# A change to a kernel

A Trainium2 kernel in raw Bass for eight cores. Each change is traced through the code before it is run; then its result is given, and at the end why.

## The inputs

From the reference program:

~~~python
kernel_name = 'mk_prb_d1_jaxref_1024_f3efc2'
def setup_inputs(seed: int = 0):
    np.random.seed(seed)
    _w = jnp.asarray
    def _L0_attn_setup():
        import jax, jax.numpy as jnp
        import numpy as np
        NUM_HEADS = 16
        DIM = 1024
        HARMONICS = 32
        B, L = (2, 2048)
        def holo_linear(x, basis, phase, amp):
            resonance = jnp.einsum('bli,hi->blh', x, basis)
            w = amp * jnp.cos(phase)
            return jnp.einsum('blh,oh->blo', resonance, w)
        key = jax.random.key(seed)
        ks = jax.random.split(key, 13)
        two_pi = 2.0 * np.pi
        def make_proj(k0, k1):
            basis = jax.random.normal(k0, (HARMONICS, DIM), dtype=jnp.float32)
            basis = basis / jnp.linalg.norm(basis, axis=1, keepdims=True)
            phase = jax.random.normal(k1, (DIM, HARMONICS), dtype=jnp.float32) * two_pi
            amp = jnp.ones((DIM, HARMONICS), dtype=jnp.float32) / HARMONICS
            return (basis, phase, amp)
        x = jax.random.normal(ks[0], (B, L, DIM), dtype=jnp.float32)
        bq, pq, aq = make_proj(ks[1], ks[2])
        bk, pk, ak = make_proj(ks[3], ks[4])
        bv, pv, av = make_proj(ks[5], ks[6])
        bo, po, ao = make_proj(ks[7], ks[8])
        return {'x': x, 'basis_q': bq, 'phase_q': pq, 'amp_q': aq, 'basis_k': bk, 'phase_k': pk, 'amp_k': ak, 'basis_v': bv, 'phase_v': pv, 'amp_v': av, 'basis_o': bo, 'phase_o': po, 'amp_o': ao}
    _L0_attn_in = _L0_attn_setup()
    def _L0_ffn_setup():
        import jax, jax.numpy as jnp
        import numpy as np
        B, S, D = (1, 2048, 1024)
        E, K, F = (8, 2, 1408)
        NS = 2
        SCALE = 2.5
        def _swiglu_mlp(x, wg, wu, wd):
            return jax.nn.silu(x @ wg) * (x @ wu) @ wd
        key = jax.random.key(seed)
        ks = jax.random.split(key, 8)
        s = 0.02
        return {'hidden_states': jax.random.normal(ks[0], (B, S, D), jnp.float32), 'gate_w': jax.random.normal(ks[1], (E, D), jnp.float32) * s, 'w_gate': jax.random.normal(ks[2], (E, D, F), jnp.float32) * s, 'w_up': jax.random.normal(ks[3], (E, D, F), jnp.float32) * s, 'w_down': jax.random.normal(ks[4], (E, F, D), jnp.float32) * s, 'sw_gate': jax.random.normal(ks[5], (D, F * NS), jnp.float32) * s, 'sw_up': jax.random.normal(ks[6], (D, F * NS), jnp.float32) * s, 'sw_down': jax.random.normal(ks[7], (F * NS, D), jnp.float32) * s}
    _L0_ffn_in = _L0_ffn_setup()
    _d = {
        "L0_attn_x": _L0_attn_in["x"],
        "L0_attn_basis_q": _L0_attn_in["basis_q"],
        "L0_attn_phase_q": _L0_attn_in["phase_q"],
        "L0_attn_amp_q": _L0_attn_in["amp_q"],
        "L0_attn_basis_k": _L0_attn_in["basis_k"],
        "L0_attn_phase_k": _L0_attn_in["phase_k"],
        "L0_attn_amp_k": _L0_attn_in["amp_k"],
        "L0_attn_basis_v": _L0_attn_in["basis_v"],
        "L0_attn_phase_v": _L0_attn_in["phase_v"],
        "L0_attn_amp_v": _L0_attn_in["amp_v"],
        "L0_attn_basis_o": _L0_attn_in["basis_o"],
        "L0_attn_phase_o": _L0_attn_in["phase_o"],
        "L0_attn_amp_o": _L0_attn_in["amp_o"],
        "L0_ffn_gate_w": _L0_ffn_in["gate_w"],
        "L0_ffn_w_gate": _L0_ffn_in["w_gate"],
        "L0_ffn_w_up": _L0_ffn_in["w_up"],
        "L0_ffn_w_down": _L0_ffn_in["w_down"],
        "L0_ffn_sw_gate": _L0_ffn_in["sw_gate"],
        "L0_ffn_sw_up": _L0_ffn_in["sw_up"],
        "L0_ffn_sw_down": _L0_ffn_in["sw_down"],
    }
    _x0 = _d["L0_attn_x"]
    _d["L0_attn_x"] = jax.random.normal(jax.random.fold_in(jax.random.key(seed), 1), (8, 2048, 1024), dtype=_x0.dtype)
    del _x0
    return _d
~~~

## The kernel

This version passes the check below. Parts that the changes do not touch are left out, as marked.

~~~python
import numpy as np
from contextlib import ExitStack
import concourse.bass as bass
import concourse.mybir as mybir
from concourse.bass_utils import run_bass_kernel_spmd
F32 = mybir.dt.float32
BF16 = mybir.dt.bfloat16
I32 = mybir.dt.int32
AF = mybir.ActivationFunctionType
ALU = mybir.AluOpType
AX = mybir.AxisListType.X
T = 2048
D = 1024
NC8 = 8
NT = 16
NTG = 4
NHEAD = 16
HARM = 32
E = 8
NFM = 11
# ... lines 21 to 26 left out
TWO_PI = 6.283185307179586
HALF_PI = 1.5707963267948966
INV_2PI = 1.0 / TWO_PI
PI_LO = 3.1415925
# ... lines 31 to 37 left out
CASTS = [(1, 4), (1, 5)] + [(e, j) for e in range(DIRECT, E) for j in range(WPIECES)]
SECOND = ((0, 1), (2, 3))
NG = NHEAD // 4
KEYS = [(qb, g, kc) for qb in range(NTG) for g in range(NG) for kc in range(NT)]
NKEY = len(KEYS)
NSTEP = 2 * NKEY
NUNIT = NFS * NTG
# ... lines 45 to 53 left out
def step_of(q):
    return min(s for s in range(NSTEP) if blocks_done(s) > q)
def units_at(s, part):
# ... lines 57 to 67 stand in the diff
    "dxa", "dxb", "t_dn", "v_o", "doa", "dob",
    "t_g", "t_u", "t_gt", "t_x0", "t_x1", "t_y", "a_si", "a_x0", "a_x1", "a_y",
    "v_g", "v_gt", "v_y", "d_g00", "d_g01", "d_g1", "d_g2", "g_scd",
# ... lines 71 to 73 left out
def build_nc():
    nc = bass.Bass("TRN2", target_bir_lowering=False)
    x_h = nc.dram_tensor("x", [T, D], F32, kind="ExternalInput")
    par_h = nc.dram_tensor("par", [128, NPAR], F32, kind="ExternalInput")
    w_gate_h = nc.dram_tensor("w_gate", [E, D, 1408], F32, kind="ExternalInput")
    w_up_h = nc.dram_tensor("w_up", [E, D, 1408], F32, kind="ExternalInput")
    w_down_h = nc.dram_tensor("w_down", [E, 1408, D], F32, kind="ExternalInput")
    sw_gate_h = nc.dram_tensor("sw_gate", [D, 2816], F32, kind="ExternalInput")
    sw_up_h = nc.dram_tensor("sw_up", [D, 2816], F32, kind="ExternalInput")
    sw_down_h = nc.dram_tensor("sw_down", [2816, D], F32, kind="ExternalInput")
    out_h = nc.dram_tensor("out", [T, D], F32, kind="ExternalOutput")
    xn_d = nc.dram_tensor("xn_d", [T, D], BF16, kind="Internal")
    wg_d = nc.dram_tensor("wg_d", [E, D, 1408], BF16, kind="Internal")
    wu_d = nc.dram_tensor("wu_d", [E, D, 1408], BF16, kind="Internal")
    wdn_d = nc.dram_tensor("wdn_d", [E, 1408, D], BF16, kind="Internal")
    def sb(name, shape, dtype, stack, side=None):
        if side is None:
            return stack.enter_context(nc.sbuf_tensor(name, shape, dtype))
        return stack.enter_context(nc.sbuf_tensor(name, shape, dtype, side=side))
    def pt(name, shape, dtype, stack):
        return stack.enter_context(nc.psum_tensor(name, shape, dtype))
    so = ExitStack()
    ident_bf = sb("ident_bf", [128, 128], BF16, so)
    ident_f = sb("ident_f", [128, 128], F32, so)
    onesrow = sb("onesrow", [1, 128], BF16, so)
    epsln = sb("epsln", [128, 1], F32, so)
    bias128 = sb("bias128", [128, 1], F32, so)
    triu = sb("triu", [128, 128], BF16, so)
    ones_sq = sb("ones_sq", [128, 128], BF16, so)
    ls_f = sb("ls_f", [128, MT * NV], F32, so)
    tok_f = sb("tok_f", [128, MT], F32, so)
    list_w = sb("list_w", [128, E * MT], F32, so)
    tok_idx = sb("tok_idx", [128, 128], I32, so)
    ntile = sb("ntile", [128, 8], I32, so)
# ... lines 108 to 114 stand in the diff
    w_bf = sb("w_bf", [128, 4 * 256], BF16, st1)
    w_am = sb("w_am", [32, 512], BF16, st1)
    basq = sb("basq", [128, NC8 * HARM], BF16, st1)
    bask4 = sb("bask4", [128, NC8 * 128], BF16, st1)
    baso4 = sb("baso4", [128, NC8 * 128], BF16, st1)
    rhs48 = sb("rhs48", [128, NC8 * 48], BF16, st1)
    par = sb("par_sb", [128, NPAR], F32, st1)
    iota2d = sb("iota2d", [128, 128], F32, st1)
# ... lines 123 to 132 stand in the diff
    mv = [sb(f"mv{b}", [128, 2], F32, st1) for b in range(2)]
    std = [sb(f"std{b}", [128, 1], F32, st1) for b in range(2)]
    rstd = [sb(f"rstd{b}", [128, 1], F32, st1) for b in range(2)]
    nbias = [sb(f"nbias{b}", [128, 1], F32, st1) for b in range(2)]
    resq = [sb(f"resq{b}", [HARM, 512], BF16, st1) for b in range(2)]
    colmax = sb("colmax", [128, 20], F32, st1)
# ... lines 139 to 145 stand in the diff
    mk1 = sb("mk1", [128, 128], F32, st1)
    mk2 = sb("mk2", [128, 128], F32, st1)
    idxB_all = sb("idxB_all", [128, 128], F32, st1)
# ... lines 149 to 170 left out
    p_th = [pt(f"p_th{b}", [128, 1024], BF16, st1p) for b in range(2)]
    p_tl = [pt(f"p_tl{b}", [128, 1024], BF16, st1p) for b in range(2)]
    p_q = [pt(f"p_q{b}", [128, 512], F32, st1p) for b in range(2)]
# ... lines 174 to 177 left out
    g_all = sb("g_all", [128, NFS * T], BF16, st_g)
    wd_a = sb("wd_a", [128, WDA * D], BF16, st_g)
    st_x = ExitStack()
    xnh_fm = sb("xnh_fm", [128, NC8 * T], BF16, st_x)
    st_x.close()
    wd_b = sb("wd_b", [128, (NFS - WDA) * D], BF16, st_g)
    sb("wd_rest", [128, NC8 * T - (NFS - WDA) * D], BF16, st_g)
# ... lines 185 to 188 left out
    qp = sb("qp", [128, NG * T], BF16, st_a)
# ... lines 190 to 298 left out
    def weight_piece(e, j):
        b = e % 2
        kind, dst, src = weight_rows(e, j, (w_gate_h, w_up_h, w_down_h) if (e, j) not in CASTS
                                     else (wg_d, wu_d, wdn_d))
        c0, c1 = dst
# ... lines 304 to 307 left out
    def weight_rows(e, j, tensors):
        kind = j // 2
        c0, c1 = ((0, 4), (4, 8), (0, 4), (4, 8), (0, 6), (6, NFM))[j]
# ... lines 311 to 315 left out
    def tensor_program(te, S):
# ... lines 317 to 360 left out
        def expert(e):
# ... lines 362 to 436 left out
            def short_tile():
# ... lines 438 to 465 left out
                for q, rows in ((0, 128), (1, 128), (2, 96)):
                    mm = te.transpose(p_gt[:, q * 128:q * 128 + rows],
                                      g_tm[k % 2][0:rows, q * 128:(q + 1) * 128],
                                      ident_bf[0:rows, 0:rows])
# ... lines 470 to 475 left out
                for f in range(NFM):
                    off = (f % 3) * 128 + 32 * (f // 3)
                    for h in range(4):
                        mm = te.matmul(p_y[0][32 * h:32 * h + 32, 0:256],
                                       gT[k % 2][:, off:off + SHORT],
                                       wed[b][:, f * D + h * 256:f * D + h * 256 + 256],
# ... lines 482 to 497 left out
            return tile, short_tile, rest
        counts = count_registers(te)
        far_tiles(te, counts, expert)
        def head_matrices():
            te.wait_ge(S["v_w"], 1)
            te.wait_ge(S["v_k"], 1)
            for half in range(2):
                if half == 1:
                    te.wait_ge(S["t_m"], 1)
                r0 = 64 * half
                for h in range(half, NHEAD, 2):
                    c = h // 2
                    te.matmul(p_q[0][0:32, h * 32:(h + 1) * 32],
                              w_bf[r0:r0 + 64, c * 32:(c + 1) * 32],
                              w_bf[r0:r0 + 64, 256 + c * 32:256 + (c + 1) * 32],
                              start=True, stop=True)
                for h in range(half, NHEAD, 2):
                    c, q = h // 2, 32 * (h % 4)
                    mm = te.matmul(p_q[1][q:q + 32, (h // 4) * 128:(h // 4 + 1) * 128],
                                   w_bf[r0:r0 + 64, 512 + c * 32:512 + (c + 1) * 32],
# ... lines 518 to 523 stand in the diff
            if i >= 2:
                te.wait_ge(S["v_lg"], i - 1)
            elif i == 0:
                te.wait_ge(S["v_params"], 1)
            for c in range(NC8):
                te.matmul(p_g8[i % 2][:, 0:48], xnh_fm[:, c * T + i * 128:c * T + i * 128 + 128],
                          rhs48[:, c * 48:(c + 1) * 48], start=(c == 0), stop=False)
            for c in range(NC8):
                mm = te.matmul(p_g8[i % 2][:, 0:8], xnl_t[i % 2][:, c * 128:(c + 1) * 128],
# ... lines 533 to 587 stand in the diff
            mm = te.transpose(p_g8[0][0:1, k * 128:(k + 1) * 128], cm2[:, k:k + 1], ident_f[:])
        mm.then_inc(S["t_cm"], 1)
        te.wait_ge(S["v_mval"], 1)
# ... lines 591 to 597 stand in the diff
            if s >= 2:
                te.wait_ge(S["a_exp"], s - 1)
            for j in range(2):
                r0 = 32 * (2 * pr + j)
                mm = te.matmul(p_s[pr][:, j * 512:(j + 1) * 512],
                               resk4[r0:r0 + 32, kc * 128:(kc + 1) * 128],
                               qp[r0:r0 + 32, g * T + qb * 512:g * T + qb * 512 + 512],
                               start=True, stop=True)
            mm.then_inc(S["t_st"], 1)
        def weighted_values(k):
# ... lines 608 to 611 left out
            for bank, lhs in ((p_pv[0], resv[:, kc * HARM:(kc + 1) * HARM]),
# ... lines 613 to 618 left out
        def gate_up_block(q):
            m, part = q // 4, q % 4
            f, tg = m // NTG, m % NTG
            b, f0 = (f // 2) % 2, (f % 2) * 128
            if part == 1 and m in LS_UNITS:
# ... lines 624 to 631 left out
            if part == 0:
# ... lines 633 to 664 left out
        for tg in range(NTG):
            if tg == 0:
                te.wait_ge(S["v_pv"], 2 * NTG * NG)
            else:
                te.wait_ge(S["a_ro"], tg)
            te.wait_ge(S["v_rn"], NG * (tg + 1))
# ... lines 671 to 705 left out
    def vector_program(v, S):
        own = 0
        def chain(inst):
            nonlocal own
            own += 1
            inst.then_inc(S["v_self"], 1)
        v.wait_ge(S["g_iota"], 1)
# ... lines 713 to 717 left out
        v.memset(ones_sq[:], 1.0).then_inc(S["v_const"], 1)
        def expert(e):
            k0 = e * MT
            def tile(t):
                k = k0 + t
                def glu(blk):
# ... lines 724 to 729 left out
                    v.scalar_tensor_tensor(g_tm[k % 2][:, f0:f0 + fn], silu[n % 2][:, 0:fn],
                                           list_w[:, k:k + 1],
                                           p_u[n % 2][:, 0:fn],
                                           ALU.mult, ALU.mult).then_inc(S["v_g"], 1)
# ... lines 734 to 751 left out
            def short_tile():
# ... lines 753 to 758 left out
                v.scalar_tensor_tensor(g_tm[k % 2][:, 0:384], silu[1][:, 0:384],
                                       w4[:, e:e + 1], p_u[1][:, 0:384],
                                       ALU.mult, ALU.mult).then_inc(S["v_g"], 3 * left)
# ... lines 762 to 779 left out
        def stats(i):
            b = i % 2
            v.wait_ge(S[f"dx{i % 4}"], 16 * (i // 4 + 1))
            chain(v.bn_stats(bst[b][:, 0:6], x_tm[i % 4][:, 0:512]))
            chain(v.bn_stats(bst[b][:, 6:12], x_tm[i % 4][:, 512:1024]))
            v.wait_ge(S["v_self"], own)
            v.bn_aggr(mv[b][:], bst[b][:]).then_inc(S["v_bn"], 1)
        def rstd_nbias(i):
            b = i % 2
            v.wait_ge(S["a_sd"], i + 1)
            if i >= 2:
                v.wait_ge(S["a_xn"], i - 1)
            chain(v.reciprocal(rstd[b][:], std[b][:]))
            v.wait_ge(S["v_self"], own)
            v.tensor_scalar(nbias[b][:], mv[b][:, 0:1], rstd[b][:], -1.0, ALU.mult,
# ... lines 795 to 822 stand in the diff
                            ALU.mult).then_inc(S["v_w"], 1)
# ... lines 824 to 843 stand in the diff
            v.tensor_copy(gt4[:], p_q[1][:, :]).then_inc(S["v_m"], 1)
        def logits_out(i):
            v.wait_ge(S["t_g8"], i + 1)
            v.tensor_reduce(lg_all[:, i * 8:(i + 1) * 8],
                            bass.AP(p_g8[i % 2], 0, [[512, 128], [1, 8], [8, 2]]), AX, ALU.add)
            v.tensor_copy(resv[:, i * HARM:(i + 1) * HARM],
                          p_g8[i % 2][:, 16:48]).then_inc(S["v_lg"], 1)
        def keys_out(tg):
            v.wait_ge(S["t_k"], tg + 1)
            v.tensor_copy(resk4[:, tg * 512:(tg + 1) * 512], p_q[0][:, :]).then_inc(S["v_k"], 1)
# ... lines 854 to 903 stand in the diff
        v.wait_ge(S["t_cm"], 1)
        chain(v.tensor_reduce(mrow[:, 0:2], p_g8[0][0:1, 0:256].rearrange("p (k t) -> p k t", k=2),
                              AX, ALU.max))
        v.wait_ge(S["v_self"], own)
        v.tensor_tensor(mval[:], mrow[:, 0:1], mrow[:, 1:2], ALU.mult).then_inc(S["v_mval"], 1)
        v.wait_ge(S["t_bb"], 1)
        v.tensor_single_scalar(bias128[:], p_g8[0][:, 256:257], -4.0,
                               ALU.mult).then_inc(S["v_bias"], 1)
# ... lines 912 to 916 left out
        def route_shift():
            v.wait_ge(S["v_lg"], NT)
            chain(v.tensor_reduce(m16[:], v3(lg_all), AX, ALU.max))
            v.wait_ge(S["v_self"], own)
            v.tensor_tensor(v3(s_all), v3(lg_all), b3(m16), ALU.subtract).then_inc(S["v_sub"], 1)
        def route_first():
            v.wait_ge(S["a_exps"], 1)
            chain(v.tensor_reduce(z16[:], v3(s_all), AX, ALU.add))
# ... lines 925 to 927 left out
            chain(v.tensor_tensor(v3(s_all), v3(s_all), b3(z16), ALU.mult))
            v.wait_ge(S["v_self"], own)
            chain(v.tensor_reduce(m16[:], v3(s_all), AX, ALU.max))
# ... lines 931 to 933 left out
            v.wait_ge(S["g_iota"], 2)
            chain(v.scalar_tensor_tensor(tmp_all[:], eq_all[:], -BIG, idxB_all[:],
                                         ALU.mult, ALU.add))
            v.wait_ge(S["v_self"], own)
            chain(v.tensor_reduce(a16[:], v3(tmp_all), AX, ALU.min))
# ... lines 939 to 941 left out
        def route_second():
            v.wait_ge(S["v_self"], own)
            chain(v.tensor_tensor(tmp_all[:], s_all[:], mk1[:], ALU.mult))
# ... lines 945 to 994 left out
        def route_pieces():
            v.wait_ge(S["g_iota"], 6)
# ... lines 997 to 1007 left out
        def route_slots():
            v.wait_ge(S["v_self"], own)
            v.wait_ge(S["g_iota"], 3)
# ... lines 1011 to 1043 left out
        def build_lists(e):
# ... lines 1045 to 1054 left out
            v.tensor_tensor(oh_v.ap().rearrange("p (i j v) -> p i j v", i=NT, j=MT),
# ... lines 1056 to 1058 left out
                            ALU.mult).then_inc(S["v_oh"], 1)
        def take_lists(e):
# ... lines 1061 to 1066 left out
            chain(v.scalar_tensor_tensor(tok_f[:], got[:, :, 1], 128.0, got[:, :, 0],
                                         ALU.mult, ALU.add))
            chain(v.tensor_tensor(w, got[:, :, 2], got[:, :, 3], ALU.add))
            v.wait_ge(S["v_self"], own)
            v.tensor_copy(tok_idx[:, e * MT:(e + 1) * MT], tok_f[:]).then_inc(S["v_idx"], 1)
            chain(v.tensor_tensor(w, w, got[:, :, 4], ALU.add))
        def swish(m):
# ... lines 1074 to 1077 left out
            v.scalar_tensor_tensor(hg[b][:], th[b][:], 1.0, p_f[0][:, :], ALU.add,
                                   ALU.mult).then_inc(S["v_h"], 1)
        def swiglu(m):
            b, f, tg = m % 2, m // NTG, m % NTG
            v.wait_ge(S["t_xu"], m + 1)
            v.wait_ge(S["v_h"], m + 1)
            v.scalar_tensor_tensor(
                bass.AP(g_all, (4 * tg * NFS + f) * 128, [[NFS * T, 128], [NFS * 128, 4], [1, 128]]),
                hg[b].ap().rearrange("p (i t) -> p i t", i=4), 0.5,
                p_f[1].ap().rearrange("p (i t) -> p i t", i=4), ALU.mult,
                ALU.mult).then_inc(S["v_gl"], 1)
# ... lines 1089 to 1094 left out
        def invert(n, part):
# ... lines 1096 to 1098 left out
            chain(v.reciprocal(rz[:, part * 128:part * 128 + 128],
                               z_sb[:, part * 128:part * 128 + 128]))
        def normalise(n):
            qb, g = n // NG, n % NG
            v.wait_ge(S["v_self"], own)
# ... lines 1104 to 1111 stand in the diff
                if k == 1:
                    take_group(n)
                elif 2 <= k < 6:
                    invert(n, k - 2)
                elif k == 6:
# ... lines 1117 to 1119 left out
            elif s == 2:
                route_first()
            elif s == 6:
                route_second()
            elif s == 10:
                route_counts()
            elif s == 14:
                route_weights()
            elif s == 18:
# ... lines 1129 to 1148 left out
        for i in range(NT):
# ... lines 1150 to 1153 left out
            v.wait_ge(S["t_dn"], i + 1)
            v.tensor_tensor(o4[b][:], x4[b][:], p_o[b][:, :], ALU.add).then_inc(S["v_o"], 1)
        load_counts(v, counts)
# ... lines 1157 to 1163 stand in the diff
                k = k0 + t
                if t == 0:
                    s.activation(mark_s[:, 4 * e:4 * e + 1], epsln[:], AF.Silu)
# ... lines 1167 to 1173 left out
                if t + 1 < MT:
# ... lines 1175 to 1177 left out
                    s.activation(xgT1[(t + 1) % 2][:], p_xt[:, :], AF.Copy).then_inc(S["a_x1"], 1)
                if t == 0 and e + 1 < E:
                    s.wait_ge(S["t_x0"], e + 2)
                    s.activation(xgT0[(e + 1) % 2][:], p_gt[:, :], AF.Copy).then_inc(S["a_x0"], 1)
# ... lines 1182 to 1184 left out
                elif e >= 1:
                    s.wait_ge(S["g_scd"], e)
                s.activation(y_sb[k % 2][:, 0:512], p_y[0][:, :], AF.Copy).then_inc(S["a_y"], 1)
            def short_tile():
# ... lines 1189 to 1191 left out
                s.activation(mark_s[:, 4 * e + 1:4 * e + 2], epsln[:],
# ... lines 1193 to 1199 left out
                for h in (0, 1):
                    cp = s.activation(y_sb[k % 2][0:32, h * 256:(h + 1) * 256],
                                      p_y[0][32 * h:32 * h + 32, 0:256], AF.Copy)
                cp.then_inc(S["a_y"], left)
            def rest(n, asked):
                left = MT - n
                if asked == n and left >= 1:
                    s.activation(mark_s[:, 4 * e + 1:4 * e + 2], epsln[:],
                                 AF.Copy).then_inc(S["a_si"], 3 * left)
                    s.activation(mark_s[:, 4 * e + 2:4 * e + 3], epsln[:],
                                 AF.Copy).then_inc(S["a_y"], left)
                if asked == n and left >= 2:
                    s.activation(mark_s[:, 4 * e + 3:4 * e + 4], epsln[:],
                                 AF.Copy).then_inc(S["a_x1"], left - 1)
            return tile, short_tile, rest
        counts = count_registers(s)
# ... lines 1216 to 1267 stand in the diff
            if k >= 4:
                s.wait_ge(S["t_pv"], k // 2 - 1)
            s.activation(p_sb[k % 4][:], p_s[k % 2][:, :], AF.Exp,
                         scale=0.125, bias=bias128[:]).then_inc(S["a_exp"], 1)
            if k == 1:
                s.wait_ge(S["v_sub"], 1)
                s.activation(s_all[:], s_all[:], AF.Exp).then_inc(S["a_exps"], 1)
            for m in units_at(k, 1):
# ... lines 1276 to 1278 left out
                s.activation(th[m % 2][:], p_f[0][:, :], AF.Tanh,
                             scale=0.5).then_inc(S["a_th"], 1)
        for tg in range(NTG):
            s.wait_ge(S["t_ro"], tg + 1)
            s.activation(reso4[:, tg * 512: tg * 512 + 512], p_pv[0][:, :],
                         AF.Copy).then_inc(S["a_ro"], 1)
# ... lines 1285 to 1287 left out
        s.activation(xgT0[0][:], p_gt[:, :], AF.Copy).then_inc(S["a_x0"], 1)
        for e in range(E):
            expert_tiles(s, e, counts[e], *expert(e))
    def gpsimd_program(g, S):
        g.iota(iota2d[:, :], [[1, 128]], channel_multiplier=-1,
               allow_small_or_imprecise_dtypes=True).then_inc(S["g_iota"], 1)
        g.iota(v3(idxB_all), [[0, 16], [1, 8]], base=int(BIG), channel_multiplier=0,
               allow_small_or_imprecise_dtypes=True).then_inc(S["g_iota"], 1)
        g.iota(v3(tokid), [[128, 16], [0, 8]], channel_multiplier=1,
               allow_small_or_imprecise_dtypes=True).then_inc(S["g_iota"], 1)
        val = vals.ap().rearrange("p (i e v) -> p i e v", i=NT, e=E)
        g.iota(val[:, :, :, 0], [[0, NT], [0, E]], channel_multiplier=1,
               allow_small_or_imprecise_dtypes=True).then_inc(S["g_iota"], 1)
        g.iota(val[:, :, :, 1], [[1, NT], [0, E]], channel_multiplier=0,
               allow_small_or_imprecise_dtypes=True).then_inc(S["g_iota"], 1)
        g.iota(iota_p[:, :], [[1, 128]], channel_multiplier=0,
               allow_small_or_imprecise_dtypes=True).then_inc(S["g_iota"], 1)
        def load_piece(e, j):
            dst, src = weight_piece(e, j)
            g.dma_start(dst, src).then_inc(S[f"dw{'gud'[j // 2]}{('_first', '_second')[e]}"], 16)
        def gather(dst, e, t, done):
            g.indirect_dma_start(dst[:, :], None, xn_d[:, :],
                                 bass.IndirectOffsetOnAxis(ap=slot_col(tok_idx, e, t), axis=0)
                                 ).then_inc(S[done], 16)
        def expert(e):
# ... lines 1313 to 1317 left out
            def tile(t):
# ... lines 1319 to 1337 left out
                g.indirect_dma_start(
                    out_h[:, :], bass.IndirectOffsetOnAxis(ap=slot_col(tok_idx, e, t), axis=0),
                    y_sb[k % 2][:, :], None, compute_op=ALU.add).then_inc(S[f"d_sc_{e}"], 16)
            def short_tile():
# ... lines 1342 to 1345 left out
                g.indirect_dma_start(
# ... lines 1347 to 1349 left out
                    compute_op=ALU.add).then_inc(S[f"d_sc_{e}"], 16)
# ... lines 1351 to 1373 left out
                            src[:, p * 256:(p + 1) * 256].rearrange("(c p) f -> p c f", p=128)
                            ).then_inc(S[f"dws{b}"], 16)
        def load_down(dst, f0, f1):
# ... lines 1377 to 1389 stand in the diff
            elif i == 9:
                load_pair(1)
        def cast_piece(n):
            e, j = CASTS[n]
            kind, _, src = weight_rows(e, j, (w_gate_h, w_up_h, w_down_h))
            _, _, dst = weight_rows(e, j, (wg_d, wu_d, wdn_d))
            g.dma_start(dst, src).then_inc(S["d_cast"], 16)
# ... lines 1397 to 1406 left out
        load_down(wd_b[:, 0:7 * D], WDA, WDA + 7)
        load_down(wd_b[:, 7 * D:14 * D], WDA + 7, NFS)
        g.wait_ge(S["v_rn"], NTG * NG)
        g.wait_ge(S["t_ro"], NTG)
        for j in range(4):
            load_piece(0, j)
        g.wait_ge(S["t_dn"], 4)
        for j in (4, 5):
# ... lines 1415 to 1422 stand in the diff
        gather(xg0[1], 1, 0, "d_g01")
        load_counts(g, counts)
# ... lines 1425 to 1427 left out
        gather(xgr[1], 0, 3, "d_gr1_0")
        gather(xgr[0], 0, 4, "d_gr0_0")
# ... lines 1430 to 1441 stand in the diff
                             ).then_inc(S[f"dx{i % 4}"], 16)
        sy.wait_ge(S["t_xu"], NUNIT)
        for i in range(2):
            sy.dma_start(x4[i][:, :], x_h[i * 128:(i + 1) * 128, :]
                         ).then_inc(S["dxa"] if i == 0 else S["dxb"], 16)
        for i in range(NT):
            b = i % 2
            sy.wait_ge(S["v_o"], i + 1)
            if i + 2 < NT:
                sy.dma_start(x4[b][:, :], x_h[(i + 2) * 128:(i + 3) * 128, :]
                             ).then_inc(S["dxa"] if b == 0 else S["dxb"], 16)
            sy.dma_start(out_h[i * 128:(i + 1) * 128, :], o4[b][:, :]
                         ).then_inc(S["doa"] if b == 0 else S["dob"], 16)
        sy.wait_ge(S["doa"], 16 * (NT // 2))
        sy.wait_ge(S["dob"], 16 * (NT // 2))
        sy.wait_ge(S["d_cast"], 16 * len(CASTS))
        for j in (4, 5):
            dst, src = weight_piece(1, j)
            sy.dma_start(dst, src).then_inc(S["dwd_second"], 16)
        for e in range(DIRECT, E):
            sy.wait_ge(S["t_y"], 2 * MT * (e - 1))
            for j in range(WPIECES):
                dst, src = weight_piece(e, j)
                sy.dma_start(dst, src).then_inc(S[f"dw{'gud'[j // 2]}{e % 2}"], 16)
    with ExitStack() as st_sem:
        S = {nm: st_sem.enter_context(nc.semaphore(nm)) for nm in SEM_NAMES}
        with nc.Block() as block:
# ... lines 1469 to 1472 left out
            block.sync(lambda sy: sync_program(sy, S))
# ... lines 1474 to 1508 left out
~~~

## The check

Each version is built for the chip and then run in the instruction-level simulator with its race detector on. The run must end, and the outputs must be finite and agree with the reference within bounds. A version can fail by a data race, a semaphore race, a deadlock, NaN or inf, wrong values, a read of memory that it has not written, or a refusal by the build. The simulator fills memory that was never written with NaN and refuses most reads of bytes that still belong to an earlier tile.

## Change 1, to the kernel above

~~~diff
--- before.py
+++ after.py
@@ -57,11 +57,11 @@
     return [q // 4 for q in range(blocks_done(s - 1), blocks_done(s)) if q % 4 == part]
 C_BQ, C_BK, C_BV, C_BO, C_GW, C_PH, C_AM, NPAR = 0, 256, 512, 768, 1024, 1088, 2112, 3136
 SEM_NAMES = (
-    "g_iota", "d_par", "v_self", "v_const", "v_cwred", "a_sin", "v_params", "v_w",
+    "g_iota", "d_par", "d_ph", "g_self", "v_turns", "g_cw", "v_self", "v_const", "a_sin", "v_params", "v_w",
     "t_m", "v_m", "dx0", "dx1", "dx2", "dx3", "v_bn", "a_sd", "v_nb", "a_xn", "v_xnh", "g_xnl",
-    "dxn0", "dxn1",
+    "dxn0", "dxn1", "dxn2", "dxn3",
     "t_th", "t_tl", "a_fm", "a_xl", "t_g8", "v_lg", "t_k", "v_k", "t_rq", "a_rq",
-    "t_qp", "a_qp", "v_cm", "t_cm", "v_mval", "t_bb", "v_bias",
+    "t_qp", "a_qp", "v_qp", "g_cm", "v_cm", "t_cm", "v_mval", "t_bb", "v_bias",
     "v_sub", "a_exps", "v_mask", "t_rk", "v_rk", "v_nt", "v_oh", "t_ls", "v_ls", "v_idx",
     "t_st", "a_exp", "t_pv", "v_pv", "v_rn", "t_ro", "a_ro",
     "dws0", "dws1", "dwd", "t_xg", "a_th", "v_h", "t_xu", "v_gl",
@@ -108,7 +108,7 @@
     short_f = sb("short_f", [128, 16], F32, so)
     w4 = sb("w4", [128, E], F32, so)
     mark_v = sb("mark_v", [1, 3 * E], F32, so)
-    mark_s = sb("mark_s", [128, 4 * E + 1], F32, so)
+    mark_s = sb("mark_s", [128, 4 * E + 2], F32, so)
     w_bd = sb("w_bd", [128, D], BF16, so)
     reso4 = sb("reso4", [128, T], BF16, so)
     st1 = ExitStack()
@@ -123,10 +123,11 @@
     cw_t = sb("cw_t", [128, 1024], F32, st1)
     cw_k = sb("cw_k", [128, 1024], I32, st1)
     cw_f = sb("cw_f", [128, 1024], F32, st1)
+    cw_y = sb("cw_y", [128, 1024], F32, st1)
     gwd = sb("gwd", [128, 64], F32, st1)
     x_tm = [sb(f"x_tm{b}", [128, D], F32, st1) for b in range(4)]
     xn_f = [sb(f"xn_f{b}", [128, D], F32, st1) for b in range(2)]
-    xnh_tm = [sb(f"xnh_tm{b}", [128, D], BF16, st1) for b in range(2)]
+    xnh_tm = [sb(f"xnh_tm{b}", [128, D], BF16, st1) for b in range(4)]
     xnl_tm = [sb(f"xnl_tm{b}", [128, D], BF16, st1) for b in range(2)]
     xnl_t = [sb(f"xnl_t{b}", [128, D], BF16, st1) for b in range(2)]
     bst = [sb(f"bst{b}", [128, 12], F32, st1) for b in range(2)]
@@ -139,7 +140,7 @@
     cm2 = sb("cm2", [128, 2], F32, st1)
     mrow = sb("mrow", [1, 4], F32, st1)
     mval = sb("mval", [1, 1], BF16, st1)
-    sb("scratch_end", [128, 8448], BF16, st1)
+    sb("scratch_end", [128, 4352], BF16, st1)
     lg_all = sb("lg_all", [128, 128], F32, st1)
     s_all = sb("s_all", [128, 128], F32, st1)
     eq_all = sb("eq_all", [128, 128], F32, st1)
@@ -518,6 +519,22 @@
                                    baso4[r0:r0 + 64, c * 128:(c + 1) * 128],
                                    start=True, stop=True)
                 mm.then_inc(S["t_m"], 1)
+        def high_transposes(i):
+            te.wait_ge(S["v_xnh"], i + 1)
+            if i >= 2:
+                te.wait_ge(S["a_fm"], i - 1)
+            for c in range(NC8):
+                mm = te.transpose(p_th[i % 2][:, c * 128:(c + 1) * 128],
+                                  xnh_tm[i % 4][:, c * 128:(c + 1) * 128], ident_bf[:])
+            mm.then_inc(S["t_th"], 1)
+        def low_transposes(i):
+            te.wait_ge(S["g_xnl"], i + 1)
+            if i >= 2:
+                te.wait_ge(S["a_xl"], i - 1)
+            for c in range(NC8):
+                mm = te.transpose(p_tl[i % 2][:, c * 128:(c + 1) * 128],
+                                  xnl_tm[i % 2][:, c * 128:(c + 1) * 128], ident_bf[:])
+            mm.then_inc(S["t_tl"], 1)
         def logits_and_v(i):
             te.wait_ge(S["a_fm"], i + 1)
             te.wait_ge(S["a_xl"], i + 1)
@@ -533,55 +550,62 @@
                                rhs48[:, c * 48:c * 48 + 8], start=False, stop=(c == NC8 - 1))
             mm.then_inc(S["t_g8"], 1)
         def project_k(tg):
-            if tg >= 1:
-                te.wait_ge(S["a_qp"], 4 * tg - 1)
+            te.wait_ge(S["a_fm"], 4 * tg + 4)
+            if tg == 0:
+                te.wait_ge(S["v_m"], 1)
+            else:
+                te.wait_ge(S["a_qp"], 2 * tg)
             for c in range(NC8):
                 mm = te.matmul(p_q[0][:, :], bask4[:, c * 128:(c + 1) * 128], fm(xnh_fm, c, tg),
                                start=(c == 0), stop=(c == NC8 - 1))
             mm.then_inc(S["t_k"], 1)
         def project_q(tg):
+            te.wait_ge(S["a_fm"], 4 * tg + 4)
             if tg == 0:
                 te.wait_ge(S["v_m"], 2)
             else:
-                te.wait_ge(S["a_qp"], 4 * tg)
+                te.wait_ge(S["v_qp"], 2 * tg)
             for c in range(NC8):
                 mm = te.matmul(p_q[1][0:HARM, :], basq[:, c * HARM:(c + 1) * HARM],
                                fm(xnh_fm, c, tg), start=(c == 0), stop=(c == NC8 - 1))
             mm.then_inc(S["t_rq"], 1)
+        def queries(tg, pair):
             te.wait_ge(S["a_rq"], tg + 1)
-            te.wait_ge(S["v_k"], tg + 1)
-            for g in range(NG):
-                if g >= 2:
-                    te.wait_ge(S["a_qp"], 4 * tg + g - 1)
+            for g in (2 * pair, 2 * pair + 1):
+                if g == 0:
+                    te.wait_ge(S["v_k"], tg + 1)
+                elif g == 2:
+                    te.wait_ge(S["a_qp"], 2 * tg + 1)
+                elif g == 3:
+                    te.wait_ge(S["v_qp"], 2 * tg + 1)
                 te.matmul(p_q[g % 2][:, :], w_am[:, g * 128:(g + 1) * 128], resq[tg % 2][:, :],
                           start=True, stop=True).then_inc(S["t_qp"], 1)
+        def tokens_done(j):
+            if j == 4:
+                head_matrices()
+            if j >= 5 and j % 4 == 1:
+                project_k(j // 4 - 1)
+            elif j >= 6 and j % 4 == 2:
+                project_q(j // 4 - 1)
+            elif j >= 7 and j % 4 == 3:
+                queries(j // 4 - 1, 0)
+            elif j >= 8 and j % 4 == 0:
+                queries(j // 4 - 2, 1)
         for i in range(NT):
-            b = i % 2
-            te.wait_ge(S["v_xnh"], i + 1)
-            if i >= 2:
-                te.wait_ge(S["a_fm"], i - 1)
-            for c in range(NC8):
-                mm = te.transpose(p_th[b][:, c * 128:(c + 1) * 128],
-                                  xnh_tm[b][:, c * 128:(c + 1) * 128], ident_bf[:])
-            mm.then_inc(S["t_th"], 1)
-            te.wait_ge(S["g_xnl"], i + 1)
-            if i >= 2:
-                te.wait_ge(S["a_xl"], i - 1)
-            for c in range(NC8):
-                mm = te.transpose(p_tl[b][:, c * 128:(c + 1) * 128],
-                                  xnl_tm[b][:, c * 128:(c + 1) * 128], ident_bf[:])
-            mm.then_inc(S["t_tl"], 1)
+            high_transposes(i)
             if i >= 1:
-                logits_and_v(i - 1)
-            if i >= 4 and i % 4 == 0:
-                project_k(i // 4 - 1)
-            if i == 6:
-                head_matrices()
-            if i >= 7 and i % 4 == 3:
-                project_q((i - 7) // 4)
-        logits_and_v(NT - 1)
+                low_transposes(i - 1)
+            if i >= 3:
+                logits_and_v(i - 3)
+            tokens_done(i)
+        low_transposes(NT - 1)
+        tokens_done(NT)
         project_k(NTG - 1)
         project_q(NTG - 1)
+        for i in range(NT - 3, NT):
+            logits_and_v(i)
+        queries(NTG - 1, 0)
+        queries(NTG - 1, 1)
         te.wait_ge(S["v_cm"], 1)
         te.wait_ge(S["v_lg"], NT)
         for k in range(2):
@@ -591,7 +615,6 @@
         te.matmul(p_g8[0][:, 256:257], onesrow[:], mval[:],
                   start=True, stop=True).then_inc(S["t_bb"], 1)
         te.wait_ge(S["v_bias"], 1)
-        te.wait_ge(S["a_qp"], NG * NTG)
         def scores(s):
             qb, g, kc = KEYS[s // 2]
             pr = s % 2
@@ -795,28 +818,12 @@
                             ALU.mult).then_inc(S["v_nb"], 1)
         P = par[:, C_PH:C_PH + 1024]
         def cos_turns():
-            v.wait_ge(S["d_par"], 16)
+            v.wait_ge(S["d_ph"], 16)
             chain(v.tensor_scalar(cw_t[:], P, HALF_PI, INV_2PI, ALU.add, ALU.mult))
             v.wait_ge(S["v_self"], own)
             chain(v.tensor_copy(cw_k[:], cw_t[:]))
             v.wait_ge(S["v_self"], own)
-            chain(v.tensor_copy(cw_f[:], cw_k[:]))
-            chain(v.tensor_single_scalar(cw_t[:], P, HALF_PI, ALU.add))
-        def cos_reduce():
-            v.wait_ge(S["v_self"], own)
-            chain(v.scalar_tensor_tensor(cw_t[:], cw_f[:], -TWO_PI, cw_t[:], ALU.mult, ALU.add))
-            v.wait_ge(S["v_self"], own)
-            chain(v.tensor_single_scalar(cw_f[:], cw_t[:], PI_LO, ALU.is_gt))
-            v.wait_ge(S["v_self"], own)
-            chain(v.scalar_tensor_tensor(cw_t[:], cw_f[:], -TWO_PI, cw_t[:], ALU.mult, ALU.add))
-        def cos_clamp():
-            v.wait_ge(S["v_self"], own)
-            chain(v.tensor_single_scalar(cw_f[:], cw_t[:], -PI_LO, ALU.is_lt))
-            v.wait_ge(S["v_self"], own)
-            chain(v.scalar_tensor_tensor(cw_t[:], cw_f[:], TWO_PI, cw_t[:], ALU.mult, ALU.add))
-            v.wait_ge(S["v_self"], own)
-            v.tensor_scalar(cw_t[:], cw_t[:], PI_LO, -PI_LO, ALU.min,
-                            ALU.max).then_inc(S["v_cwred"], 1)
+            v.tensor_copy(cw_f[:], cw_k[:]).then_inc(S["v_turns"], 1)
         def cos_weights():
             v.wait_ge(S["a_sin"], 1)
             v.tensor_tensor(w_bf[:], cw_f[:], par[:, C_AM:C_AM + 1024],
@@ -824,20 +831,23 @@
         def col(c0, n):
             return par[:, c0:c0 + NC8 * n].rearrange("p (c h) -> p c h", c=NC8)
         rhs_v = rhs48.ap().rearrange("p (c h) -> p c h", c=NC8)
-        def bases():
-            v.wait_ge(S["d_par"], 16)
-            chain(v.tensor_copy(rhs_v[:, :, 0:8], col(C_GW, 8)))
-            v.tensor_copy(rhs_v[:, :, 16:48], col(C_BV, HARM))
-            v.tensor_copy(basq[:], par[:, C_BQ:C_BQ + 256])
-            for dst, c0 in ((bask4, C_BK), (baso4, C_BO)):
+        def bases(part):
+            if part == 0:
+                v.wait_ge(S["d_par"], 32)
+                chain(v.tensor_copy(rhs_v[:, :, 0:8], col(C_GW, 8)))
+                v.tensor_copy(rhs_v[:, :, 16:48], col(C_BV, HARM))
+                v.wait_ge(S["v_self"], own)
+                chain(v.tensor_tensor(gwd.ap().rearrange("p (c h) -> p c h", c=NC8), col(C_GW, 8),
+                                      rhs_v[:, :, 0:8], ALU.subtract))
+                v.wait_ge(S["v_self"], own)
+                v.tensor_copy(rhs_v[:, :, 8:16],
+                              gwd.ap().rearrange("p (c h) -> p c h", c=NC8)
+                              ).then_inc(S["v_params"], 1)
+                v.tensor_copy(basq[:], par[:, C_BQ:C_BQ + 256])
+            else:
+                dst, c0 = ((baso4, C_BO), (bask4, C_BK))[part - 1]
                 v.tensor_copy(dst.ap().rearrange("p (c r h) -> p c r h", c=NC8, r=4),
                               bass.AP(par, c0, [[NPAR, 128], [HARM, NC8], [0, 4], [1, HARM]]))
-            v.wait_ge(S["v_self"], own)
-            chain(v.tensor_tensor(gwd.ap().rearrange("p (c h) -> p c h", c=NC8), col(C_GW, 8),
-                                  rhs_v[:, :, 0:8], ALU.subtract))
-            v.wait_ge(S["v_self"], own)
-            v.tensor_copy(rhs_v[:, :, 8:16],
-                          gwd.ap().rearrange("p (c h) -> p c h", c=NC8)).then_inc(S["v_params"], 1)
         def matrices_out():
             v.wait_ge(S["t_m"], 2)
             v.tensor_copy(w_am[:], p_q[0][0:32, :]).then_inc(S["v_m"], 1)
@@ -854,50 +864,68 @@
             v.wait_ge(S["v_k"], tg + 1)
             chain(v.tensor_reduce(colmax[:, 16 + tg:17 + tg], resk4[:, tg * 512:(tg + 1) * 512],
                                   AX, ALU.max, apply_absolute_value=True))
-        def query_max(tg):
-            for g in range(NG):
-                v.wait_ge(S["a_qp"], 4 * tg + g + 1)
-                chain(v.tensor_reduce(colmax[:, 4 * tg + g:4 * tg + g + 1],
-                                      qp[:, g * T + tg * 512:g * T + tg * 512 + 512],
-                                      AX, ALU.max, apply_absolute_value=True))
+        def query_out(tg, g):
+            v.wait_ge(S["t_qp"], 4 * tg + g + 1)
+            v.tensor_copy(qp[:, g * T + tg * 512:g * T + tg * 512 + 512],
+                          p_q[g % 2][:, :]).then_inc(S["v_qp"], 1)
+        def query_max(tg, g):
+            if g % 2 == 0:
+                v.wait_ge(S["a_qp"], 2 * tg + g // 2 + 1)
+            else:
+                v.wait_ge(S["v_qp"], 2 * tg + g // 2 + 1)
+            chain(v.tensor_reduce(colmax[:, 4 * tg + g:4 * tg + g + 1],
+                                  qp[:, g * T + tg * 512:g * T + tg * 512 + 512],
+                                  AX, ALU.max, apply_absolute_value=True))
+        cos_turns()
         stats(0)
         rstd_nbias(0)
         for i in range(NT):
-            b = i % 2
-            if i >= 2:
-                v.wait_ge(S["t_th"], i - 1)
-                v.wait_ge(S["g_xnl"], i - 1)
-                v.wait_ge(S[f"dxn{b}"], 16 * (i // 2))
+            if i >= 4:
+                v.wait_ge(S["t_th"], i - 3)
+                v.wait_ge(S["g_xnl"], i - 3)
+                v.wait_ge(S[f"dxn{i % 4}"], 16 * (i // 4))
             v.wait_ge(S["v_nb"], i + 1)
-            v.tensor_scalar(xnh_tm[b][:], x_tm[i % 4][:], rstd[b][:], nbias[b][:], ALU.mult,
-                            ALU.add).then_inc(S["v_xnh"], 1)
+            v.tensor_scalar(xnh_tm[i % 4][:], x_tm[i % 4][:], rstd[i % 2][:], nbias[i % 2][:],
+                            ALU.mult, ALU.add).then_inc(S["v_xnh"], 1)
             if i + 1 < NT:
                 stats(i + 1)
-            if i == 1:
-                bases()
-            elif i == 2:
-                cos_turns()
-            elif i == 3:
-                cos_reduce()
-            elif i == 4:
-                cos_clamp()
-            elif i == 5:
-                cos_weights()
-            if i >= 2:
-                logits_out(i - 2)
-            if i >= 5 and i % 4 == 1:
-                keys_out(i // 4 - 1)
-            if i == 6:
-                matrices_out()
+            if i >= 8 and i % 4 == 0:
+                query_out(i // 4 - 2, 1)
             if i >= 9 and i % 4 == 1:
-                query_max((i - 9) // 4)
+                query_out(i // 4 - 2, 3)
+            if i >= 4:
+                logits_out(i - 4)
             if i + 1 < NT:
                 rstd_nbias(i + 1)
-        logits_out(NT - 2)
-        logits_out(NT - 1)
-        query_max(NTG - 2)
+            if i < 2:
+                bases(i)
+            elif i == 3:
+                cos_weights()
+                bases(2)
+            elif i == 5:
+                matrices_out()
+            if i >= 6 and i % 4 == 2:
+                keys_out(i // 4 - 1)
+            if i >= 10 and i % 4 == 2:
+                query_max(i // 4 - 2, 0)
+                query_max(i // 4 - 2, 1)
+            if i >= 11 and i % 4 == 3:
+                query_max(i // 4 - 2, 2)
+                query_max(i // 4 - 2, 3)
+        query_out(NTG - 2, 1)
+        logits_out(NT - 4)
+        query_out(NTG - 2, 3)
+        for g in range(NG):
+            query_max(NTG - 2, g)
         keys_out(NTG - 1)
-        query_max(NTG - 1)
+        for i in range(NT - 3, NT):
+            logits_out(i)
+        query_out(NTG - 1, 1)
+        query_max(NTG - 1, 0)
+        query_out(NTG - 1, 3)
+        query_max(NTG - 1, 1)
+        query_max(NTG - 1, 2)
+        query_max(NTG - 1, 3)
         v.wait_ge(S["v_self"], own)
         chain(v.tensor_reduce(cm2[:, 0:1], colmax[:, 0:16], AX, ALU.max))
         v.tensor_reduce(cm2[:, 1:2], colmax[:, 16:20], AX, ALU.max).then_inc(S["v_cm"], 1)
@@ -1104,8 +1132,6 @@
             v.wait_ge(S["t_pv"], NT * (n + 1))
             v.tensor_tensor(qp[:, g * T + qb * 512:g * T + qb * 512 + 512], r_sb[:], rz[:],
                             ALU.mult).then_inc(S["v_rn"], 1)
-        v.wait_ge(S["dxn0"], 128)
-        v.wait_ge(S["dxn1"], 128)
         for s in range(NSTEP + 8):
             n, k = (s - 32) // 32, (s - 32) % 32
             if n >= 0:
@@ -1157,7 +1183,6 @@
         for e in range(E):
             expert_tiles(v, e, counts[e], *expert(e))
     def scalar_program(s, S):
-        s.dma_start(par[:, :], par_h[:, :]).then_inc(S["d_par"], 16)
         def expert(e):
             k0 = e * MT
             def tile(t):
@@ -1216,52 +1241,65 @@
         far_tiles(s, counts, expert)
         s.wait_ge(S["v_const"], 1)
         s.activation(mark_s[:, 4 * E:4 * E + 1], epsln[:], AF.Sqrt)
-        def evict(i):
-            b = i % 2
+        def high_out(i):
             s.wait_ge(S["t_th"], i + 1)
             s.activation(xnh_fm.ap().rearrange("p (c t) -> p c t", c=NC8)
                          [:, :, i * 128:(i + 1) * 128],
-                         p_th[b].ap().rearrange("p (c t) -> p c t", c=NC8),
+                         p_th[i % 2].ap().rearrange("p (c t) -> p c t", c=NC8),
                          AF.Copy).then_inc(S["a_fm"], 1)
+        def low_out(i):
             s.wait_ge(S["t_tl"], i + 1)
             if i >= 2:
                 s.wait_ge(S["t_g8"], i - 1)
-            s.activation(xnl_t[b][:], p_tl[b][:, :], AF.Copy).then_inc(S["a_xl"], 1)
-        def queries_out(tg):
+            s.activation(xnl_t[i % 2][:], p_tl[i % 2][:, :], AF.Copy).then_inc(S["a_xl"], 1)
+        def projected_out(tg):
             s.wait_ge(S["t_rq"], tg + 1)
             if tg >= 2:
                 s.wait_ge(S["t_qp"], 4 * (tg - 1))
             s.activation(resq[tg % 2][:], p_q[1][0:HARM, :], AF.Copy).then_inc(S["a_rq"], 1)
-            for g in range(NG):
-                s.wait_ge(S["t_qp"], 4 * tg + g + 1)
-                s.activation(qp[:, g * T + tg * 512:g * T + tg * 512 + 512], p_q[g % 2][:, :],
-                             AF.Copy).then_inc(S["a_qp"], 1)
+        def query_out(tg, g):
+            s.wait_ge(S["t_qp"], 4 * tg + g + 1)
+            s.activation(qp[:, g * T + tg * 512:g * T + tg * 512 + 512], p_q[g % 2][:, :],
+                         AF.Copy).then_inc(S["a_qp"], 1)
         def std_dev(i):
             s.wait_ge(S["v_bn"], i + 1)
             if i >= 2:
                 s.wait_ge(S["v_nb"], i - 1)
             s.activation(std[i % 2][:], mv[i % 2][:, 1:2], AF.Sqrt,
                          bias=epsln[:]).then_inc(S["a_sd"], 1)
+        def query_step(j):
+            if j >= 7 and j % 4 == 3:
+                projected_out(j // 4 - 1)
+            elif j >= 8 and j % 4 == 0:
+                query_out(j // 4 - 2, 0)
+            elif j >= 9 and j % 4 == 1:
+                query_out(j // 4 - 2, 2)
         std_dev(0)
         for i in range(NT):
-            b = i % 2
             s.wait_ge(S["v_nb"], i + 1)
             if i >= 2:
                 s.wait_ge(S["g_xnl"], i - 1)
-            s.activation(xn_f[b][:], x_tm[i % 4][:], AF.Identity, scale=rstd[b][:],
-                         bias=nbias[b][:]).then_inc(S["a_xn"], 1)
+            s.activation(xn_f[i % 2][:], x_tm[i % 4][:], AF.Identity, scale=rstd[i % 2][:],
+                         bias=nbias[i % 2][:]).then_inc(S["a_xn"], 1)
+            if i >= 1:
+                high_out(i - 1)
             if i + 1 < NT:
                 std_dev(i + 1)
-            if i >= 1:
-                evict(i - 1)
-            if i == 4:
-                s.wait_ge(S["v_cwred"], 1)
+            if i == 2:
+                s.wait_ge(S["g_cw"], 1)
                 s.activation(cw_f[:], cw_t[:], AF.Sin, scale=-1.0).then_inc(S["a_sin"], 1)
-            if i >= 8 and i % 4 == 0:
-                queries_out((i - 8) // 4)
-        evict(NT - 1)
-        queries_out(NTG - 2)
-        queries_out(NTG - 1)
+            query_step(i)
+            if i >= 2:
+                low_out(i - 2)
+        high_out(NT - 1)
+        query_step(NT)
+        low_out(NT - 2)
+        query_step(NT + 1)
+        low_out(NT - 1)
+        projected_out(NTG - 1)
+        query_out(NTG - 1, 0)
+        query_out(NTG - 1, 2)
+        s.activation(mark_s[:, 4 * E + 1:4 * E + 2], epsln[:], AF.Exp)
         s.wait_ge(S["v_bias"], 1)
         for k in range(NSTEP):
             s.wait_ge(S["t_st"], k + 1)
@@ -1377,13 +1415,31 @@
             g.dma_start(dst.rearrange("p (c f) -> p c f", c=f1 - f0),
                         sw_down_h[f0 * 128:f1 * 128, :].rearrange("(c p) f -> p c f", p=128)
                         ).then_inc(S["dwd"], 16)
+        own_g = 0
+        def link(inst):
+            nonlocal own_g
+            own_g += 1
+            inst.then_inc(S["g_self"], 1)
+        g.wait_ge(S["d_ph"], 16)
+        link(g.tensor_single_scalar(cw_y[:], par[:, C_PH:C_PH + 1024], HALF_PI, ALU.add))
+        g.wait_ge(S["g_self"], own_g)
+        g.wait_ge(S["v_turns"], 1)
+        link(g.scalar_tensor_tensor(cw_t[:], cw_f[:], -TWO_PI, cw_y[:], ALU.mult, ALU.add))
+        g.wait_ge(S["g_self"], own_g)
+        link(g.tensor_scalar(cw_f[:], cw_t[:], PI_LO, -TWO_PI, ALU.is_gt, ALU.mult))
+        link(g.tensor_scalar(cw_y[:], cw_t[:], -PI_LO, TWO_PI, ALU.is_lt, ALU.mult))
+        g.wait_ge(S["g_self"], own_g)
+        link(g.tensor_tensor(cw_t[:], cw_t[:], cw_f[:], ALU.add))
+        g.wait_ge(S["g_self"], own_g)
+        link(g.tensor_tensor(cw_t[:], cw_t[:], cw_y[:], ALU.add))
+        g.wait_ge(S["g_self"], own_g)
+        g.tensor_scalar(cw_t[:], cw_t[:], PI_LO, -PI_LO, ALU.min, ALU.max).then_inc(S["g_cw"], 1)
         for i in range(NT):
-            b = i % 2
             g.wait_ge(S["v_xnh"], i + 1)
             g.wait_ge(S["a_xn"], i + 1)
             if i >= 2:
                 g.wait_ge(S["t_tl"], i - 1)
-            g.tensor_tensor(xnl_tm[b][:], xn_f[b][:], xnh_tm[b][:],
+            g.tensor_tensor(xnl_tm[i % 2][:], xn_f[i % 2][:], xnh_tm[i % 4][:],
                             ALU.subtract).then_inc(S["g_xnl"], 1)
             if i == 6:
                 load_pair(0)
@@ -1415,8 +1471,8 @@
             load_piece(0, j)
         g.wait_ge(S["t_dn"], 8)
         g.wait_ge(S["v_idx"], E)
-        g.wait_ge(S["dxn0"], 128)
-        g.wait_ge(S["dxn1"], 128)
+        for b in range(4):
+            g.wait_ge(S[f"dxn{b}"], 64)
         gather(xg0[0], 0, 0, "d_g00")
         gather(xgn[1], 0, 1, "d_g1")
         gather(xgn[2], 0, 2, "d_g2")
@@ -1430,12 +1486,17 @@
         for e in range(E):
             expert_tiles(g, e, counts[e], *expert(e))
     def sync_program(sy, S):
-        for i in range(4):
+        sy.dma_start(par[:, C_PH:C_AM], par_h[:, C_PH:C_AM]).then_inc(S["d_ph"], 16)
+        for i in range(2):
+            sy.dma_start(x_tm[i][:, :], x_h[i * 128:(i + 1) * 128, :]).then_inc(S[f"dx{i}"], 16)
+        for lo, hi in ((0, C_PH), (C_AM, NPAR)):
+            sy.dma_start(par[:, lo:hi], par_h[:, lo:hi]).then_inc(S["d_par"], 16)
+        for i in range(2, 4):
             sy.dma_start(x_tm[i][:, :], x_h[i * 128:(i + 1) * 128, :]).then_inc(S[f"dx{i}"], 16)
         for i in range(NT):
             sy.wait_ge(S["v_xnh"], i + 1)
-            sy.dma_start(xn_d[i * 128:(i + 1) * 128, :], xnh_tm[i % 2][:, :]
-                         ).then_inc(S[f"dxn{i % 2}"], 16)
+            sy.dma_start(xn_d[i * 128:(i + 1) * 128, :], xnh_tm[i % 4][:, :]
+                         ).then_inc(S[f"dxn{i % 4}"], 16)
             if i + 4 < NT:
                 sy.wait_ge(S["a_xn"], i + 1)
                 sy.dma_start(x_tm[i % 4][:, :], x_h[(i + 4) * 128:(i + 5) * 128, :]
~~~

### Trace

1. The diff in order.
- `SEM_NAMES`: `v_cwred` goes; `d_ph`, `g_self`, `v_turns`, `g_cw`, `dxn2`, `dxn3`, `v_qp`, `g_cm` come.
- SBUF: `mark_s` gains a column, `cw_y` is new, `xnh_tm` has four slots, `scratch_end` shrinks.
- TensorE: `high_transposes`, `low_transposes`, new waits in `project_k` and `project_q`, `queries` split by pair, schedule in `tokens_done`; final `a_qp` wait removed.
- VectorE: `cos_turns` shortened, `bases(part)`, `query_out` for odd g, new main loop, two `dxn` waits removed.
- ScalarE: `par` DMA moved away, `high_out`/`low_out`, even g only, Sin at i == 2, an Exp marker.
- GpSimd: cosine range reduction; `dxn` waits of 64 on four semaphores.
- SyncE: `par` in three DMAs, stores rotate over four slots.

2. Space. `cw_y` adds 1024 x 4 = 4096 bytes and two more `xnh_tm` slots add 2 x 2048 = 4096. `scratch_end` drops from 8448 to 4352 bf16, which is 8192 bytes. The sums match, so `lg_all` and its followers stay in place. `mark_s` grows by 4 bytes. Closed.

3. Loading of `par`. The phase columns 1088..2112 raise `d_ph` to 16; columns 0..1088 and 2112..3136 raise `d_par` to 32. `cos_turns` and GpSimd wait `d_ph` 16. `bases(0)` waits `d_par` 32, where both DMAs must be complete, and `cos_weights` follows it on VectorE. No partial-count wait is met.

4. Cosine chain. VectorE writes `cw_t`, `cw_k`, `cw_f`, then raises `v_turns`. GpSimd fills `cw_y` with P + pi/2, waits `v_turns`, and overwrites `cw_t`. VectorE's read of `cw_t` was done before `v_turns`, by `v_self`. The two comparisons write `cw_f` and `cw_y`, with `g_self` waits before the sums. The clamp raises `g_cw`, and ScalarE's Sin reads `cw_t`. Every operand is in SBUF, so GpSimd touches no PSUM. The values are P + pi/2 - 2 pi k, corrected at both ends and clamped, as before.

5. Four-slot `xnh_tm`. At i = 4 VectorE waits `t_th` 1, `g_xnl` 1 and `dxn0` 16, so block 0's three readers are done. At i = 15 it waits `t_th` 12, `g_xnl` 12, `dxn3` 48, covering block 11. The ring closes inside the loop.

6. Query banks. `queries(tg, 0)` writes g = 0 to `p_q[0]` after `v_k` tg+1, and g = 1 to `p_q[1]` after `a_rq` tg+1. g = 2 waits `a_qp` 2tg+1 and g = 3 waits `v_qp` 2tg+1. For tg = 1, `project_k` waits `a_qp` 2 and `project_q` waits `v_qp` 2, so both banks are evacuated. For the last tg the counts are 6 and 6 before projection. This satisfies the Trainium skill's PSUM page, which asks for a guard per bank and quadrant between engines. The removed `a_qp` wait before scores is covered: `query_max` waits all eight of `a_qp` and `query_out` copies all eight of `v_qp` before `v_cm`, hence before `v_bias`.

7. Start of the projections. TensorE runs i = 0..3 with transposes and `logits_and_v(0)`; `tokens_done(0)` to `tokens_done(3)` call nothing. At i = 4 it runs `high_transposes(4)`, `low_transposes(3)`, `logits_and_v(1)`, then `tokens_done(4)`, which calls `head_matrices()`. The body of that function is outside every hunk and keeps both opening lines:
`te.wait_ge(S["v_w"], 1)`
`te.wait_ge(S["v_k"], 1)`.
Is `v_w` reachable? `cos_weights` runs on VectorE at i = 3 after `a_sin` 1, which ScalarE raises at its i = 2 after `g_cw`. It is.

8. Is `v_k` reachable at that point? Its printed increment is in `keys_out(tg)`, once per tg, after `v.wait_ge(S["t_k"], tg + 1)`. `t_k` is raised in `project_k`. On TensorE, `project_k(0)` is called from `tokens_done(5)`: j = 5 gives `j >= 5 and j % 4 == 1` and 5 // 4 - 1 = 0. That is one iteration after `head_matrices()`, on the same engine stream. Also, `project_k(0)` itself now waits `v_m` 1, which `matrices_out` raises only after `t_m` 2, the end of `head_matrices`.

9. Could something else raise `v_k`? The consumers use `v_k` tg+1 as a count of evacuated key groups, and an extra early increment would break those counts. The old order confirms the role: `project_k(0)` at i = 4, `keys_out(0)` on VectorE at i = 5, `head_matrices()` at i = 6. There the wait held back overwriting `p_q[0]` until the keys had left it. The new order reverses the two calls and leaves the wait.

10. The cycle with values: TensorE stops at i = 4 with `v_k` = 0, `t_k` = 0, `t_m` = 0. VectorE proceeds to i = 5, where `rstd_nbias` may still progress, and then `matrices_out()` waits `t_m` 2. `keys_out(0)` stands at VectorE i = 6, behind it. Even if VectorE reached `keys_out(0)`, `t_k` would be 0. Nothing breaks the loop.

11. Remaining places. The removed `dxn0`/`dxn1` waits stood before the attention loop; VectorE's ring now waits only through block 11's store, so stores 12 to 15 are unordered with later reuse of those bytes on VectorE. The scratch up to `scratch_end` totals about 90,100 bytes, close to `g_all`'s 22 x 2048 x 2 = 90,112 if NFS is 22, which suggests an overlay. The exit calls deciding it are left out. Such a race would lie after step 10's stop. `g_cm` has no printed user and harms nothing.

12. Weighing. The possible DRAM-store race belongs to the attention phase, which is not reached. The cycle in steps 7 to 10 holds on every schedule: a wait in `head_matrices` needs an increment that follows a later instruction of the same TensorE stream. The forecast is a run that stops in the prologue with TensorE waiting on `v_k`.

Verdict before the run: it deadlocks (chance of passing: 3 in 100).

### Result

The version was refused by the build.

~~~text
ValueError: I-37167: Engine Pool is invalid for TensorScalarPtr instruction. Must be DVE. A scalar_tensor_tensor runs only on the Vector engine (DVE), and the compiler refuses the program. Use nc.vector.scalar_tensor_tensor
  line 1540, in kernel: _NC_CACHE = build_nc()
  line 1533, in build_nc: block.gpsimd(lambda g: gpsimd_program(g, S))
  line 1533, in <lambda>: block.gpsimd(lambda g: gpsimd_program(g, S))
  line 1427, in gpsimd_program: link(g.scalar_tensor_tensor(cw_t[:], cw_f[:], -TWO_PI, cw_y[:], ALU.mult, ALU.add))
~~~

## Trying a fix

The message refuses `link(g.scalar_tensor_tensor(cw_t[:], cw_f[:], -TWO_PI, cw_y[:], ALU.mult, ALU.add))` at line 1427: that instruction runs only on DVE, and change 1 moved it to Pool. A repair that keeps the move can make the multiply and the add two Pool instructions, the second waiting on `g_self`. No other printed Pool line uses this form. Once built, the version would meet the cycle of steps 7 to 10: `head_matrices` waits `v_k` 1 although `project_k(0)` now follows it; `v_m` already guards `p_q[0]`, so that wait goes. Step 11's removed `dxn` waits likely guarded `xnh_tm` against VectorE's `g_all` writes: the ring covers stores up to 11 only, so four waits of 64 return before the attention loop.

~~~diff
--- before.py
+++ after.py
@@ -502,5 +502,4 @@
         def head_matrices():
             te.wait_ge(S["v_w"], 1)
-            te.wait_ge(S["v_k"], 1)
             for half in range(2):
                 if half == 1:
@@ -1133,4 +1132,6 @@
             v.tensor_tensor(qp[:, g * T + qb * 512:g * T + qb * 512 + 512], r_sb[:], rz[:],
                             ALU.mult).then_inc(S["v_rn"], 1)
+        for b in range(4):
+            v.wait_ge(S[f"dxn{b}"], 64)
         for s in range(NSTEP + 8):
             n, k = (s - 32) // 32, (s - 32) % 32
@@ -1425,5 +1426,7 @@
         g.wait_ge(S["g_self"], own_g)
         g.wait_ge(S["v_turns"], 1)
-        link(g.scalar_tensor_tensor(cw_t[:], cw_f[:], -TWO_PI, cw_y[:], ALU.mult, ALU.add))
+        link(g.tensor_single_scalar(cw_f[:], cw_f[:], -TWO_PI, ALU.mult))
+        g.wait_ge(S["g_self"], own_g)
+        link(g.tensor_tensor(cw_t[:], cw_f[:], cw_y[:], ALU.add))
         g.wait_ge(S["g_self"], own_g)
         link(g.tensor_scalar(cw_f[:], cw_t[:], PI_LO, -TWO_PI, ALU.is_gt, ALU.mult))
~~~

The two Pool instructions compute the same reduction, and `own_g` counts the added one. TensorE can pass `head_matrices`, after which `v_m` 1 admits `project_k(0)`. Each `dxn` semaphore receives four stores, so 64 is reachable and no store waits for the attention loop. The remaining risks are a build refusal of the Pool comparisons in `tensor_scalar`, which the first refusal may have hidden, and an overlay in left-out lines. The traced prologue counts close, so a pass is more likely. Chance of passing: 77 in 100.

The patched version passed the check.

The run confirms that the build accepts the split and that the check passes; the patched version was not run on a chip. The third hunk cures the refusal and keeps the reduction on GpSimd, at one more instruction and wait; returning that step to VectorE was another place. No run tested a hunk alone, and the `dxn` waits rest on left-out lines: they give up any overlap of VectorE's attention loop with the last stores.

## Why change 1 failed

The rule that decides is the message's own: a `scalar_tensor_tensor` runs only on the Vector engine. Before the change the same operation stood in `cos_reduce`, as `chain(v.scalar_tensor_tensor(cw_t[:], cw_f[:], -TWO_PI, cw_t[:], ALU.mult, ALU.add))`, and being issued on VectorE protected it. The refusal comes while `build_nc()` runs `gpsimd_program`, so no wait is ever executed.

On a chip. The build refuses this version, so no program exists and nothing reaches a chip.

The trace in hindsight. Step 4 went wrong. It closed the cosine chain with "Every operand is in SBUF, so GpSimd touches no PSUM". That checks where the operands live, and assumes that the engine accepts each instruction. The diff showed the place to ask: `v.scalar_tensor_tensor` is removed and `g.scalar_tensor_tensor` added, and every other printed `scalar_tensor_tensor` is called on `v`.

The cycle of steps 7 to 10 holds in the printed code, but the build refuses before it can run. Step 12 therefore forecast a real fault as the outcome, although another that the trace had missed is met earlier. The patched version deletes the wait, and its run ends; no run showed the cycle by itself.

Step 11's race over the last stores is likely, and was never run by itself. The patched version orders those stores before VectorE's attention loop, so its pass does not show whether the race was real.

To carry over. When a change moves a compute instruction to another engine, check that the engine accepts that instruction form as well as its operands' memory. Here `scalar_tensor_tensor` is refused on GpSimd at build, before any fault of waiting can appear.
